# A change to a kernel

A Trainium2 kernel in raw Bass. Each change is traced through the code before it is run; then its result is given, and at the end why.

## The inputs

From the reference program:

~~~python
kernel_name = 'mk_xattn_ffn_d1_seqx_r2_6e580a'
~~~

The reference program's inputs, by name, type and shape:

~~~text
x: float32 [4, 2048, 512]
ctx_1024: float32 [4, 154, 512]
L0_xattn_Wq: float32 [512, 512]
L0_xattn_bq: float32 [512]
L0_xattn_Wk: float32 [512, 512]
L0_xattn_bk: float32 [512]
L0_xattn_Wv: float32 [512, 512]
L0_xattn_bv: float32 [512]
L0_xattn_Wo: float32 [512, 512]
L0_xattn_bo: float32 [512]
L0_ffn_w1: float32 [2048, 512]
L0_ffn_conv_w: float32 [2048, 1, 3]
L0_ffn_conv_b: float32 [2048]
L0_ffn_w2: float32 [512, 2048]
~~~

## The kernel

This version passes the check below. Parts that the changes do not touch are left out, as marked.

~~~python
from contextlib import ExitStack
import concourse.bass as bass
from concourse import mybir
ALU = mybir.AluOpType
ACT = mybir.ActivationFunctionType
AX = mybir.AxisListType
F32 = mybir.dt.float32
F16 = mybir.dt.float16
F8 = mybir.dt.float8e4
P = 128
HALF = 1536.0
ROUND = 1.5 * 2.0 ** 23
WS = 256.0
# ... lines 14 to 17 left out
def build(nc, x, ctx_in, Wq, bq, Wk, bk, Wv, bv, Wo, bo, w1, conv_w, conv_b, w2, out):
    NBATCH, L, D = x.shape
    S = ctx_in.shape[1]
    CH = w1.shape[0]
    HD = 32
    NG = D // P
    J = P // HD
    H = NG * J
    KT = D // P
    CT = CH // P
    TB = 512
    TT = TB // P
    BPB = L // TB
    NB = NBATCH * BPB
# ... lines 32 to 35 left out
    PAIR = 2 * S
# ... lines 37 to 39 left out
    xf = x.rearrange("b l d -> (b l) d")
    of = out.rearrange("b l d -> (b l) d")
# ... lines 42 to 44 left out
    fx_d = nc.dram_tensor("fx_scratch", (3 * NB + 1, D), F32).ap()
    def at(t, per, k):
        return t * per + k
    with ExitStack() as ctx:
        def sb(name, shape, dt):
            return ctx.enter_context(nc.sbuf_tensor(name, shape, dt))
        def sem(name):
            return ctx.enter_context(nc.semaphore(name))
# ... lines 53 to 68 left out
        csum2 = sb("csum2", [1, D], F16)
# ... lines 70 to 72 left out
        kB = sb("kB", [P, NG, J * S], F16)
# ... lines 74 to 83 stand in the diff
        xqT = sb("xqT", [P, KT, TB], F16)
        srow = sb("srow", [P, TB], F32)
        h = sb("h", [P, CT // 2, TB, 2], F32)
        GW = TB + 2
# ... lines 88 to 96 left out
        st1 = sb("st1", [P, TT, 6], F32)
        mv1 = sb("mv1", [P, TT, 2], F32)
        nw1 = sb("nw1", [P, 4, TT], F32)
        nb1 = sb("nb1", [P, TT], F32)
        st2 = sb("st2", [P, TT, 6], F32)
        mv2 = sb("mv2", [P, TT, 2], F32)
# ... lines 103 to 109 stand in the diff
        negm = sb("negm", [P, TT, H], F16)
        negmT = sb("negmT", [H, TB], F16)
        ps = ctx.enter_context(nc.psum_tensor("ps", [P, 8, 512], F32))
        A = [ps[:, i, :] for i in range(6)]
        F = [ps[:, 6 + i, :] for i in range(2)]
        TURN = [A[0], A[1], A[4], A[5]]
        OT = [A[5], A[4], F[0], F[1]]
        OB = [A[4], A[5], F[0], F[1]]
# ... lines 118 to 131 left out
        fhq = xnf[:, 896:1024].bitcast(F16)[:, 0:CT * NF].rearrange("p (c t) -> p c t", c=CT)
# ... lines 133 to 135 left out
        fmv = xnf[0:N3, 1160:1162]
# ... lines 137 to 142 stand in the diff
            if s == NB:
                return A[4 + i % 2]
# ... lines 145 to 150 stand in the diff
            bank = A[4] if k < 2 else A[5] if s == NB - 1 else F[0]
            return bank.bitcast(F16)[:, (k % 2) * TB:(k % 2 + 1) * TB]
        def row_bank(s):
            return F[0] if s == NB - 1 else A[2]
# ... lines 155 to 158 left out
        def hlq(i):
            return osb[:, i, :].bitcast(F16)[:, 0:2 * D:2]
# ... lines 161 to 188 left out
        su_tp = sem("su_tp")
# ... lines 190 to 206 left out
        w_bias = sem("w_bias")
# ... lines 208 to 214 stand in the diff
        xt_ok = sem("xt_ok")
        xth = sem("xth")
        xtl = sem("xtl")
        q_ok = sem("q_ok")
        qh_ok = sem("qh_ok")
        ql_ok = sem("ql_ok")
        q_in = sem("q_in")
        sq_ok = sem("sq_ok")
        mx_ok = sem("mx_ok")
        mt_ok = sem("mt_ok")
        mtc = sem("mtc")
        m_in = sem("m_in")
# ... lines 227 to 232 left out
        ah_ok = sem("ah_ok")
# ... lines 234 to 239 stand in the diff
        dgs_ok = sem("dgs_ok")
# ... lines 241 to 244 left out
        fx_out = [sem("fx_out_even"), sem("fx_out_odd")]
# ... lines 246 to 263 left out
        r2c = sem("r2c")
# ... lines 265 to 268 left out
        out_ok = sem("out_ok")
        stored = sem("stored")
# ... lines 271 to 286 left out
        TAP = Share((0, 1, 2, 3, 4, 5, 6, 8, 9, 10, 11, 12, 13, 14, 15), last=(0, 2, 3, 5, 6, 8, 9, 11, 12, 14))
        SCALE = Share(tuple(range(CT)), last_but_one=(0, 1, 3, 4, 6, 7, 9, 10, 12, 14), last=(1, 4, 7, 10, 12, 14))
        EARLY = 4
# ... lines 290 to 295 stand in the diff
            a = 3 * KT + 3 * (u // 2) + 2 * (u % 2)
# ... lines 297 to 305 left out
        def _(sp):
# ... lines 307 to 310 left out
            for i, W in enumerate((Wk, Wq, Wv, Wo)):
# ... lines 312 to 316 left out
            sp.wait_ge(bias_ok, 3)
# ... lines 318 to 328 stand in the diff
                sp.dma_start(w1nat[:, c], w1.rearrange("(c p) k -> p c k", p=P)[:, c]).then_inc(w_in[k], 16)
# ... lines 330 to 333 left out
            def store_v(b):
                if b < 0:
                    for bb in range(NBATCH):
                        sp.dma_start(v_d[bb * S + P:(bb + 1) * S, :], vsb[bb * HD:bb * HD + S1, V_AT[0], :]).then_inc(v_out[0], 16)
                else:
                    sp.dma_start(v_d[b * S:b * S + P, :], vsb[:, V_AT[b + 1], :]).then_inc(v_out[1], 16)
            def fetch_kb(b):
                for j in range(J):
                    sp.dma_start(kB[j * HD:(j + 1) * HD, :, j * S:(j + 1) * S],
                                 kh_d[j * HD:(j + 1) * HD, :, bass.ds(b * S, S)]).then_inc(kb_in, 16)
            def fetch_k(b):
                for j in range(J):
                    for part, src_d in enumerate((kh_d, kh_d, kl_d)):
                        sp.dma_start(kst[part * HD:(part + 1) * HD, j:H:J, 0:S],
                                     src_d[j * HD:(j + 1) * HD, :, bass.ds(b * S, S)]).then_inc(kv_in, 16)
            def fetch_v(b):
                sp.dma_start(va[:, :, 0:HD], v_d[bass.ds(b * S, P), :].rearrange("s (h d) -> s h d", h=H)).then_inc(kv_in, 16)
                for j in range(J):
                    sp.dma_start(vt[j * HD:j * HD + S1, :, j * HV:j * HV + HD],
                                 v_d[bass.ds(b * S + P, S1), :].rearrange("s (g j d) -> s g j d", g=NG, j=J)[:, :, j, :]
                                 ).then_inc(kv_in, 16)
            def slot(s, m, batch_of):
                do_q, do_a, do_f, do_m = stages(s)
# ... lines 357 to 370 stand in the diff
                    store_v(-1)
# ... lines 372 to 374 left out
                elif do_q:
                    if s >= 3:
# ... lines 377 to 384 stand in the diff
                        sp.wait_ge(pv_ok, at(s, NS, NS))
# ... lines 386 to 393 left out
                if do_q:
# ... lines 395 to 398 left out
                    for j in range(J):
                        for part, which in enumerate((0, 1, 0)):
                            sp.dma_start(qs[part * HD:(part + 1) * HD, j:H:J, :],
                                         qhl[j * HD:(j + 1) * HD, which, :, :]).then_inc(q_in, 16)
                if s == -1:
                    sp.wait_ge(su_kvh, 2 * NG + 3)
# ... lines 405 to 418 stand in the diff
                    for b in (2, 3):
                        sp.wait_ge(su_kvh, 2 * NG + 2 + b)
                        store_v(b)
                if s == NB:
                    for q in fx_out:
                        sp.wait_ge(q, 16 * NB)
                    sp.wait_ge(xqt_ok, KT * NB)
                    for bb in range(NBATCH):
                        sp.dma_start(fxr[9 * bb:9 * bb + 9, :], fx_d[12 * bb:12 * bb + 9, :]).then_inc(fx_in, 16)
                        sp.dma_start(fx2[3 * bb:3 * bb + 3, :], fx_d[12 * bb:12 * bb + 9, :].rearrange("(m r) d -> m r d", r=3)[:, 1, :]
                                     ).then_inc(fx_in, 16)
                if s == NB + 1:
                    sp.wait_ge(stored, 64 * (NB - 1))
                    sp.wait_ge(fx_dve, 26)
                    for bb in range(NBATCH):
                        sp.dma_start(of.rearrange("(n t) d -> n t d", t=TB)[4 * bb:4 * bb + 3, TB - 1, :],
                                     fx2[3 * bb:3 * bb + 3, :]).then_inc(stored, 16)
# ... lines 436 to 442 stand in the diff
            sp.wait_ge(stored, 64 * (NB - 1) + 16 * NBATCH + 16 * TT)
        @block.gpsimd
        def _(pool):
# ... lines 446 to 482 left out
            for j in range(J):
                gp.memset(vt[j * HD:j * HD + S1, :, j * HV + HD:(j + 1) * HV], 1.0).then_inc(const_ok, 1)
                one_by_one()
            gp.memset(kst[3 * HD:3 * HD + 1, :, 0:S], 1.0).then_inc(const_ok, 1)
            one_by_one()
# ... lines 488 to 494 stand in the diff
                        pool.wait_ge(fx_dve, 3)
                        gp.tensor_tensor(fnw[:, 1:2], fnw[:, 0:1], mhalf[0:N3, 0:1], ALU.pow).then_inc(fx_pw, 1)
                    if do_f and c in TAP.pool(s):
                        pool.wait_ge(c1_ok, at(s, CT, c + 1 - CT))
                        right = g[:, c % 4, 2:TB + 2]
                        gp.tensor_tensor(right, right, cw[:, c, 2:3].to_broadcast([P, TB]), ALU.mult).then_inc(c2m_ok, 1)
                        pool.wait_ge(c2m_ok, TAP.done(s, c))
                        gp.tensor_tensor(hc(c), hc(c), right, ALU.add).then_inc(c2p_ok, 1)
                def scaled(tiles):
# ... lines 504 to 512 stand in the diff
            slots(slot)
        @block.tensor
        def _(pe):
            mm, tp = nc.tensor.matmul, nc.tensor.transpose
            pe.wait_ge(const_ok, 1)
            for _ in range(WARM):
                mm(F[0], onesh[:, 0:P], onesh[:], start=True, stop=True)
# ... lines 520 to 551 left out
            for u in range(2 * NG):
# ... lines 553 to 562 left out
                cols = slice(half * PAIR, (half + 1) * PAIR)
# ... lines 564 to 580 left out
            def v_main(b, ns=range(len(V_TERMS) + 1)):
                bank = A[4 + (b == 2)]
# ... lines 583 to 593 left out
            def w1_turn(c):
# ... lines 595 to 599 left out
                bank = halves(F[c % 2], 512)
# ... lines 601 to 609 left out
            def w2_turn(c):
# ... lines 611 to 616 left out
                bank = halves(A[4 + c % 2], 512)
# ... lines 618 to 627 left out
            def slot(s, m, batch_of):
                do_q, do_a, do_f, do_m = stages(s)
# ... lines 630 to 633 left out
                def score(i):
                    gi, j = divmod(i, J + 1)
                    bank = A[i % 2]
                    if i < 2:
# ... lines 638 to 644 stand in the diff
                        pe.wait_ge(e_ok, at(s, NS, i - 1))
                    first = m == 0
                    if j < J:
                        hh = gi * J + j
                        r = mm(bank, kst[:, hh, 0:P], qs[0:3 * HD + 1, hh, :], start=True, stop=True)
                        if first:
                            r = mm(bank[:, 0:S], identh[:], maskk[:], start=False, stop=True, skip_group_check=True)
# ... lines 652 to 750 left out
                def project_out(i, k):
                    if i == 0 and k != 1:
                        pe.wait_ge(al_ok, at(s, NG, max(k + 1, 2)))
                    bank = OB[i]
                    for a, part in ((0, ah), (0, al), (1, ah)):
                        mm(bank, part(k)[:, i * P:(i + 1) * P], WoT[:, a, k, :], start=k == 0 and a == 0 and part is ah, stop=False)
                    if k == KT - 1:
                        mm(bank, onesh[0:2, 0:P], brow[:], start=False, stop=True).then_inc(op_ok, 1)
                def query_scores(i, k):
# ... lines 760 to 766 left out
                    if n >= 2:
                        pe.wait_ge(mx_ok, at(s, 16, 16 + n - 1))
                    masked = mq == 0 and i < 2
                    for half in range(2):
                        bank = A[2 * (n % 2) + half][:, 0:PAIR]
                        r = mm(bank, qhl[:, 0, k, i * P:(i + 1) * P], kB[:, k, half * PAIR:(half + 1) * PAIR],
                               start=True, stop=not masked)
# ... lines 774 to 791 stand in the diff
                        r.then_inc(xqt_ok, 1)
                def spread_row():
                    pe.wait_ge(dgs_ok, at(s, 1, 1))
                    if s == NB - 1:
                        pe.wait_ge(r2c, at(s, 1, 0))
                    for i in range(TT):
                        r = mm(row_bank(s)[:, i * P:(i + 1) * P], qm1[:, 0, i:i + 1].to_broadcast([P, P]), identf[:], start=True, stop=True)
# ... lines 799 to 811 left out
                def mm2(i, cs=range(CT)):
                    bank = ybank(s, i)
                    if cs[0] == 0:
                        if i == 0:
                            pe.wait_ge(hq_ok, at(s, CT, -CT))
                        if do_a and s != NB - 1:
                            if i < 3:
                                pe.wait_ge(x2_ok, at(s, TT, (1, 2, 4)[i]))
                            else:
                                pe.wait_ge(out_ok, at(s, 4, 2 - 8))
                        elif s == NB and i >= 2:
                            pe.wait_ge(out_ok, at(s, 4, i - 1 - 8))
                        mm(bank, negh[0:1, :], csum2[:], start=True, stop=False)
                    for c in cs:
                        r = mm(bank, hq(c)[:, i * P:(i + 1) * P], w2T[:, c, :], start=False, stop=c == CT - 1)
                    if cs[-1] == CT - 1:
                        r.then_inc(y_ok, 1)
# ... lines 829 to 896 left out
                for n in range(0 if s == NB - 1 else TT * NG):
                    if do_q:
# ... lines 899 to 902 left out
                        w2_colsum(n)
# ... lines 904 to 913 stand in the diff
                        mm(ybank(s, i), negh[0:1, :], csum2[:], start=True, stop=False)
# ... lines 915 to 919 left out
                                r.then_inc(y_ok, 1)
# ... lines 921 to 927 stand in the diff
                    spread_row()
# ... lines 929 to 932 left out
        def _(act):
            def copy(o, i, **kw):
                return nc.scalar.activation(o, i, ACT.Copy, **kw)
            n = 0
            for k in range(KT):
                for half in range(2):
                    act.wait_ge(su_tp, n + 1)
                    copy(ctxT[:, 0, k, half * PAIR:(half + 1) * PAIR], TURN[n % 4][:, 0:PAIR]).then_inc(su_hi, 1)
                    n += 1
            def weight_high(n):
                w, k = divmod(n - 2 * KT, KT)
                WT, ws = ((WkT, WS), (WqT, QS), (WvT, WS), (WoT, WS))[w]
                act.wait_ge(su_tp, n + 1)
                copy(WT[:, 0, k, :], TURN[n % 4][:, :], scale=ws).then_inc(su_hi, 1)
# ... lines 947 to 957 left out
            def v_copy(b):
                bank = A[5] if b in (-1, 2) else A[4]
# ... lines 960 to 988 left out
            def slot(s, m, batch_of):
                do_q, do_a, do_f, do_m = stages(s)
# ... lines 991 to 995 left out
                def neighbours(c):
                    first = G0 + (c % 4) * GW
                    last = first + TB
# ... lines 999 to 1005 left out
                def tap0(c):
# ... lines 1007 to 1010 left out
                    nc.scalar.activation(hc(c), g[:, c % 4, 0:TB], ACT.Identity, bias=cb[:, c:c + 1],
                                         scale=cw[:, c, 0:1]).then_inc(c0_ok, 1)
# ... lines 1013 to 1018 left out
                def srow_copy():
                    act.wait_ge(sr_ok, at(s, 1, 1))
                    copy(srow[:], row_bank(s)).then_inc(src, 1)
                def rounded(c):
# ... lines 1023 to 1027 left out
                    copy(hq(c), hc(c), bias=HALF).then_inc(hq_ok, 1)
                def rounded_late(c):
                    act.wait_ge(u_ok if c in SCALE.pool(s - 1) else v_ok, SCALE.done(s - 1, c))
                    copy(hq(c), hc(c), bias=HALF).then_inc(hq_ok, 1)
                def normalise1(first):
                    if first == 0:
                        act.wait_ge(ln1, at(s, 7, 14))
                    if first:
                        pass
                    elif do_a:
                        act.wait_ge(xt_ok, at(s, KT, KT))
# ... lines 1039 to 1058 stand in the diff
                if s == -1:
                    for u in range(2 * NG):
# ... lines 1061 to 1068 left out
                for c in range(CT + 1):
                    if s == NB and c == 8:
                        act.wait_ge(fx_dve, 12)
                        nc.scalar.activation(fxq, fxr, ACT.Copy, bias=HALF, scale=fq[:, 3:4]).then_inc(fx_act, 1)
                    if s == NB and c == 11:
                        act.wait_ge(fx_pe, 2)
                        copy(fxT.rearrange("p k t -> p (k t)"), halves(A[0], KT * N3)).then_inc(fx_act, 1)
                        copy(fsr, A[1][:, 0:N3]).then_inc(fx_act, 1)
# ... lines 1077 to 1085 left out
                    if do_m and s != NB + 1:
                        for k in range(EARLY + 2 * c, min(EARLY + 2 * c + 2, CT)):
                            rounded_late(k)
# ... lines 1089 to 1096 stand in the diff
                    if do_f and do_a and c > LASTU:
                        for k in SILUS[c - LASTU - 1]:
                            silu(k)
                    if do_f and not do_a and c >= 4:
                        silu(c - 4)
                if do_f:
# ... lines 1103 to 1117 left out
                if s == NB:
                    act.wait_ge(fx_dve, 25)
                    copy(fhq, fh, bias=HALF).then_inc(fx_act, 1)
                if do_q:
                    for k in range(NG):
                        q_high(k)
                if s == -1:
# ... lines 1125 to 1133 stand in the diff
                if do_f:
                    r2_copy()
                if s == 1:
# ... lines 1137 to 1145 stand in the diff
                        rounded(c)
# ... lines 1147 to 1161 stand in the diff
                if do_a:
# ... lines 1163 to 1168 left out
        def _(dve):
# ... lines 1170 to 1172 left out
            ve.tensor_scalar(osb[0:1, 0:3, :], osb[0:1, 0:3, :], WS, None, ALU.mult).then_inc(bias_ok, 1)
# ... lines 1174 to 1178 left out
            ve.tensor_tensor(bl[:, 1:3], osb[0:1, 1:3, :], kvrow[0:1, :, :], ALU.subtract).then_inc(bias_ok, 1)
# ... lines 1180 to 1203 left out
            def w_abssum(w, i):
                dve.wait_ge(w_in[i], 16 * (w + 1))
                ve.tensor_reduce(wsum[:, i * 4:(i + 1) * 4], w_part(i).rearrange("p (c k) -> p c k", k=D), AX.X, ALU.add,
                                 apply_absolute_value=True).then_inc(w_abs, 1)
# ... lines 1208 to 1223 left out
            def w1_bias():
                dve.wait_ge(w_cs, 1)
                ve.tensor_copy(bias1[:], F[0][:, 0:CT]).then_inc(w_bias, 1)
            def rsqrt(sem_, s_off, per, base, nw):
                ve.tensor_tensor(nw[:, 2, :], nw[:, 1, :], nw[:, 1, :], ALU.mult).then_inc(sem_, 1)
                dve.wait_ge(sem_, at(s_off, per, base + 1))
                ve.scalar_tensor_tensor(out=nw[:, 3, :], in0=nw[:, 2, :], scalar=-0.5, in1=nw[:, 0, :],
                                        op0=ALU.mult, op1=ALU.mult).then_inc(sem_, 1)
                dve.wait_ge(sem_, at(s_off, per, base + 2))
                ve.scalar_tensor_tensor(out=nw[:, 2, :], in0=nw[:, 3, :], scalar=1.5, in1=nw[:, 1, :],
                                        op0=ALU.add, op1=ALU.mult).then_inc(sem_, 1)
                dve.wait_ge(sem_, at(s_off, per, base + 3))
            def slot(s, m, batch_of):
# ... lines 1237 to 1244 stand in the diff
                    dve.wait_ge(ln1, at(s, 7, 8))
                    ve.memset(tick[:], 0.0)
                    for i in range(TT):
                        r = ve.bn_aggr(mv1[:, i, :], st1[:, i, :])
                    r.then_inc(ln1, 1)
                    dve.wait_ge(ln1, at(s, 7, 9))
                    ve.tensor_scalar(nw1[:, 0, :], mv1[:, :, 1], EPS, None, ALU.add).then_inc(ln1, 1)
                def norm1():
# ... lines 1253 to 1256 left out
                    ve.scalar_tensor_tensor(out=nb1[:], in0=mv1[:, :, 0], scalar=-1.0, in1=nw1[:, 2, :],
                                            op0=ALU.mult, op1=ALU.mult).then_inc(ln1, 1)
                def dequant(c):
                    if c >= 4:
                        dve.wait_ge(c2p_ok if c - 4 in TAP.pool(s) else c2_ok, TAP.done(s, c - 4))
                    if c == 0:
                        dve.wait_ge(src, at(s, 1, 0))
                    dve.wait_ge(h1_ok, at(s, CT, c + 1 - CT))
                    ve.scalar_tensor_tensor(out=g[:, c % 4, 1:TB + 1], in0=F[(c + 1) % 2], scalar=bias1[:, c:c + 1],
                                            in1=srow[:], op0=ALU.add, op1=ALU.mult).then_inc(g_ok, 1)
# ... lines 1267 to 1329 left out
                def taps(c):
                    dve.wait_ge(c0_ok, at(s, CT, c + 1 - CT))
                    ve.scalar_tensor_tensor(out=hc(c), in0=g[:, c % 4, 1:TB + 1], scalar=cw[:, c, 1:2],
                                            in1=hc(c), op0=ALU.mult, op1=ALU.add).then_inc(c1_ok, 1)
                    if c in TAP.dve(s):
                        dve.wait_ge(c1_ok, at(s, CT, c + 1 - CT))
                        ve.scalar_tensor_tensor(out=hc(c), in0=g[:, c % 4, 2:TB + 2], scalar=cw[:, c, 2:3],
                                                in1=hc(c), op0=ALU.mult, op1=ALU.add).then_inc(c2_ok, 1)
                def absmax(k):
                    dve.wait_ge(si_ok, at(s, CT, 8 * (k + 1) - CT))
                    ve.tensor_reduce((pm, r2)[k][:], h[:, 4 * k:4 * k + 4].rearrange("p a t e -> p t a e"), AX.XY, ALU.max,
                                     apply_absolute_value=True).then_inc(pm_ok, 1)
# ... lines 1342 to 1344 left out
                def absmax_last(a, b, o):
                    dve.wait_ge(si_ok, at(s, CT, 2 * b - CT))
                    ve.tensor_reduce(o[:], h[:, a:b].rearrange("p a t e -> p t a e"), AX.XY, ALU.max,
                                     apply_absolute_value=True).then_inc(pm_ok, 1)
# ... lines 1349 to 1364 left out
                def x_low(k):
                    dve.wait_ge(xth, at(s, KT, KT + k + 1))
                    ve.tensor_tensor(hl[:, 1, k, :], A[k], hl[:, 0, k, :], ALU.subtract).then_inc(xtl, 1)
                def q_low(k):
                    dve.wait_ge(qh_ok, at(s, NG, NG + k + 1))
                    ve.scalar_tensor_tensor(out=qhl[:, 1, k, :], in0=A[k], scalar=bqc[:, k:k + 1], in1=qhl[:, 0, k, :],
                                            op0=ALU.add, op1=ALU.subtract).then_inc(ql_ok, 1)
                def attention(k):
                    dve.wait_ge(pv_ok, at(s, NS, (J + 1) * (k + 1)))
                    ve.reciprocal(rz[:, k], opair(k)[:, :, :, HD]).then_inc(rz_ok, 1)
# ... lines 1375 to 1380 left out
                    ve.tensor_tensor(osb[:, k, :].rearrange("p (u e d) -> p u e d", u=2, d=HD), opair(k)[:, :, :, 0:HD],
                                     rz[:, k].unsqueeze(3).to_broadcast([P, 2, 2 * J, HD]), ALU.mult).then_inc(at_ok, 1)
                def at_low(k):
                    dve.wait_ge(ah_ok, at(s, NG, k + 1))
                    ve.tensor_tensor(al(k), OT[k], ah(k), ALU.subtract).then_inc(al_ok, 1)
                def residual(i):
# ... lines 1387 to 1405 stand in the diff
                def scaled(c):
# ... lines 1407 to 1449 stand in the diff
                            weight_low(n)
                        k_low(u)
                        if u in (2, 3):
                            norm1_part(2 * (u - 2))
                            norm1_part(2 * (u - 2) + 1)
# ... lines 1455 to 1459 left out
                    ve.tensor_scalar(bqc[:], bqc[:], QS, None, ALU.mult).then_inc(bias_ok, 1)
                for c in range(CT + 2):
# ... lines 1462 to 1470 left out
                    if s == NB and c in (10, 12, 14, 16):
                        result((c - 10) // 2)
                    if s == NB and c == 3:
                        fix_stats()
                    if s == NB and c == 7:
# ... lines 1476 to 1494 stand in the diff
                    if do_a and c in (4, 7, 10, 14):
# ... lines 1496 to 1516 left out
                if do_f and do_a:
                    absmax(1)
                    merge()
# ... lines 1520 to 1534 stand in the diff
                        if s == -1:
                            w_abssum(0, k)
                        q_low(k)
# ... lines 1538 to 1543 stand in the diff
                        scaled(c)
                    result(2)
                    for c in SCALE.dve(s)[3:]:
                        scaled(c)
                    result(3)
# ... lines 1549 to 1580 left out
~~~

## The check

Each version is built for the chip and then run in the instruction-level simulator with its race detector on. The run must end, and the outputs must be finite and agree with the reference within bounds. A version can fail by a data race, a semaphore race, a deadlock, NaN or inf, wrong values, a read of memory that it has not written, or a refusal by the build. The simulator fills memory that was never written with NaN and refuses most reads of bytes that still belong to an earlier tile. The race detector takes semaphore waits and drains, with what follows from them, as order. Queue order serves between TensorE's matmuls and transposes, except in the row-tile case below; on another engine it does not order a compute instruction's write after an earlier compute instruction's read, whatever the distance. It also counts as data races, when nothing orders them, two engines on one PSUM bank and 32-partition quadrant, reads included; two matmuls from different row tiles of one tiling mode into one bank and quadrant; and two Pool instructions in which different Q7 cores both read or both write the same 16 partitions, the cores being counted from each operand's start partition. A wait on an engine's compute instruction covers its earlier compute instructions. Most reads of SBUF or PSUM bytes last written under another tensor's name are refused, padding included.

## Change 1, to the kernel above

~~~diff
--- before.py
+++ after.py
@@ -74,10 +74,10 @@
         kst = sb("kst", [3 * HD + 1, H, SA], F16)
         va = sb("va", [P, H, HV], F32)
         vt = sb("vt", [P, NG, J * HV], F32)
-        xr = sb("xr", [P, 4, TT, D], F32)
+        xr = sb("xr", [P, 5, TT, D], F32)
         xn = sb("xn", [P, TT, D], F32)
         hl = sb("hl", [P, 2, KT, TB], F16)
-        qhl = sb("qhl", [P, 2, NG, TB], F16)
+        qhl = hl
         qs = sb("qs", [P, H, TB], F16)
         pexp = sb("pexp", [P, 3, TB], F32)
         osb = sb("osb", [P, NG, TB], F32)
@@ -103,7 +103,7 @@
         nw2 = sb("nw2", [P, 4, TT], F32)
         qm1 = sb("qm1", [P, 4, TT], F32)
         qm2 = sb("qm2", [P, 4, TT], F32)
-        qx = sb("qx", [P, 3, TT], F32)
+        qx = sb("qx", [P, TT], F32)
         qb = sb("qb", [P, 2, TT], F32)
         tick = sb("tick", [P, 1], F32)
         s2 = sb("s2", [P, 2, TT], F32)
@@ -137,6 +137,8 @@
         fnw = xnf[0:N3, 1164:1168]
         fq = xnf[0:N3, 1168:1172]
         fm2 = xnf[0:NF, 1176:1181]
+        def ring(t):
+            return xr[:, (t + 4) % 5]
         def ybank(s, i):
             if s == NB - 1:
                 return A[i]
@@ -145,6 +147,8 @@
             if s == NB + 1:
                 return (A[4], A[5], A[3], F[1])[i]
             return YB[i]
+        def centred(i):
+            return xn[:, 2 + i % 2, :]
         def halves(bank, n):
             return bank.bitcast(F16)[:, 0:n]
         def xq_half(s, k):
@@ -208,7 +212,7 @@
         csum_ok = sem("csum_ok")
         kb_in = sem("kb_in")
         kv_in = sem("kv_in")
-        x_in = sem("x_in")
+        x_in = [sem("x_in_even"), sem("x_in_odd")]
         ln1 = sem("ln1")
         pw1 = sem("pw1")
         xn_ok = sem("xn_ok")
@@ -234,6 +238,10 @@
         al_ok = sem("al_ok")
         op_ok = sem("op_ok")
         x2_ok = sem("x2_ok")
+        bn_ok = sem("bn_ok")
+        ag_ok = sem("ag_ok")
+        zx_ok = sem("zx_ok")
+        za_ok = sem("za_ok")
         ln2 = sem("ln2")
         pw2 = sem("pw2")
         xq_ok = sem("xq_ok")
@@ -290,6 +298,8 @@
         def score_tiles(c):
             n = LASTU + 1
             return range(NS * c // n, NS * (c + 1) // n) if c < n else range(0)
+        MM2_LAST = [range(2 * n, 2 * n + 2) for n in range(7)] + [range(14, 15), range(15, 16)]
+        LATE = (TT - 1) * P
         TURNS = 2 * KT + 4 * KT
         WARM = 15
         def turns_ahead(u):
@@ -318,11 +328,10 @@
             low = hqb[0:1, 0:3, :]
             sp.dma_start(brow[1:2, :], low[:, 0]).then_inc(biaslo_in, 16)
             sp.dma_start(kvrow[1:2, :, :], low[:, 1:3]).then_inc(biaslo_in, 16)
-            def load_x(t, ring):
-                sp.dma_start(xr[:, ring], xf[bass.ds(t * TB, TB), :].rearrange("(i p) d -> p i d", p=P)
-                             ).then_inc(x_in, 16)
-            sp.wait_ge(su_tp, 2 * KT)
-            load_x(0, 0)
+            def load_x(t):
+                sp.dma_start(ring(t), xf[bass.ds(t * TB, TB), :].rearrange("(i p) d -> p i d", p=P)
+                             ).then_inc(x_in[t % 2], 16)
+            load_x(0)
             for k in range(NG):
                 sp.wait_ge(su_tp, 3 * KT + k * KT)
                 c = slice(k * CG, (k + 1) * CG)
@@ -357,14 +366,14 @@
                 def store_rows(rows=range(TT)):
                     for i in rows:
                         sp.wait_ge(out_ok, at(s, 4, i + 1 - 8))
-                        sp.dma_start(of[bass.ds((s - 2) * TB + i * P, P), :], xr[:, (m + 2) % 4, i, :]).then_inc(stored, 16)
+                        sp.dma_start(of[bass.ds((s - 2) * TB + i * P, P), :], ring(s - 2)[:, i, :]).then_inc(stored, 16)
                 if s == -1:
                     for q in k_out:
                         sp.wait_ge(q, 64)
                     sp.wait_ge(const_ok, CONSTS)
                     fetch_kb(0)
                     fetch_k(0)
-                    load_x(1, 1)
+                    load_x(1)
                     sp.wait_ge(su_kvh, 2 * NG + 1)
                     store_v(0)
                     sp.wait_ge(su_kvh, 2 * NG + 2)
@@ -377,8 +386,8 @@
                         sp.wait_ge(stored, at(s, 64, -128))
                     if s == 1:
                         sp.wait_ge(su_kv, 2 * NG + 1 + NBATCH)
-                    if s != 0:
-                        load_x(s + 1, (m + 1) % 4)
+                    if s + 2 < NB:
+                        load_x(s + 2)
                     if m == BPB - 1:
                         sp.wait_ge(sq_ok, at(s, 16, 16))
                         fetch_kb(batch_of + 1)
@@ -405,14 +414,15 @@
                     store_v(1)
                 if do_a:
                     sp.wait_ge(x2_ok, at(s, TT, TT))
-                    sp.dma_start(fx_d[bass.ds(3 * s, 2), :], xr[P - 2:P, m, TT - 1, :]).then_inc(fx_out[m % 2], 16)
+                    sp.dma_start(fx_d[bass.ds(3 * s, 2), :], ring(s)[P - 2:P, TT - 1, :]).then_inc(fx_out[m % 2], 16)
                     sp.dma_start(fx_d[3 * NB:3 * NB + 1, :] if s == 0 else fx_d[bass.ds(3 * s - 1, 1), :],
-                                 xr[0:1, m, 0, :]).then_inc(fx_out[m % 2], 16)
+                                 ring(s)[0:1, 0, :]).then_inc(fx_out[m % 2], 16)
                 if do_m and do_a:
                     store_rows(range(2 if late_results(s) else TT))
                 if do_q:
-                    sp.wait_ge(mtc, at(s, 1, 2))
-                    sp.dma_start(qs[3 * HD:3 * HD + 1, :, :], negmT[:]).then_inc(m_in, 16)
+                    for n, cols in enumerate((slice(0, LATE), slice(LATE, TB))):
+                        sp.wait_ge(mtc, at(s, 2, 3 + n))
+                        sp.dma_start(qs[3 * HD:3 * HD + 1, :, cols], negmT[:, cols]).then_inc(m_in, 16)
                 if late_results(s):
                     store_rows(range(2, TT))
                 if s == -1:
@@ -436,7 +446,7 @@
                     for i in range(TT):
                         sp.wait_ge(out_ok, at(s, 4, i + 1 - 8))
                         sp.dma_start(of[(s - 2) * TB + i * P:(s - 2) * TB + (i + 1) * P, :],
-                                     xr[:, (m + 2) % 4, i, :]).then_inc(stored, 16)
+                                     ring(s - 2)[:, i, :]).then_inc(stored, 16)
                 elif s == NB:
                     store_rows()
             slots(slot)
@@ -488,7 +498,7 @@
             def slot(s, m, batch_of):
                 do_q, do_a, do_f, do_m = stages(s)
                 for c in range(CT):
-                    if do_q and c == 5:
+                    if do_q and c == 0:
                         pool.wait_ge(ln1, at(s, 7, 10))
                         gp.tensor_tensor(nw1[:, 1, :], nw1[:, 0, :], mhalf[:], ALU.pow).then_inc(pw1, 1)
                     if s == NB and c == 4:
@@ -504,9 +514,9 @@
                     for c in tiles:
                         gp.tensor_tensor(hc(c), hc(c), r2[:], ALU.mult).then_inc(u_ok, 1)
                 if do_a:
-                    pool.wait_ge(ln2, at(s, 14, 3))
+                    pool.wait_ge(ln2, at(s, 10, 1))
                     gp.tensor_tensor(nw2[:, 1, :], nw2[:, 0, :], mhalf[:], ALU.pow).then_inc(pw2, 1)
-                    pool.wait_ge(ln2, at(s, 14, 14))
+                    pool.wait_ge(ln2, at(s, 10, 10))
                 if do_f:
                     pool.wait_ge(r2c, at(s, 1, 0))
                     scaled(SCALE.pool(s))
@@ -638,7 +648,7 @@
                         if i == 0:
                             pe.wait_ge(mx_ok, at(s, 16, 16))
                             pe.wait_ge(q_in, at(s, 192, 192))
-                            pe.wait_ge(m_in, at(s, 16, 16))
+                            pe.wait_ge(m_in, at(s, 32, 32))
                             if batch is not None:
                                 pe.wait_ge(kv_in, at(batch, 272, 272))
                     else:
@@ -774,18 +784,21 @@
                         if masked:
                             r = mm(bank, identh[:], maskq[:, i].unsqueeze(1).to_broadcast([P, 2, S]), start=False, stop=True)
                     r.then_inc(sq_ok, 1)
-                def turn_maxima():
-                    pe.wait_ge(mx_ok, at(s, 16, 32))
-                    bank = halves(A[0], TB)
-                    for i in range(TT):
+                def turn_maxima(tiles):
+                    last = tiles[-1] == TT - 1
+                    pe.wait_ge(mx_ok, at(s, 16, 16 + NG * (tiles[-1] + 1)))
+                    if not last and do_f:
+                        pe.wait_ge(r2c, at(s, 1, 0))
+                    bank = halves(A[0] if last else F[0], TB)
+                    for i in tiles:
                         r = tp(bank[0:H, i * P:(i + 1) * P], negm[:, i, :], identh[:])
                     r.then_inc(mt_ok, 1)
                 def turn_xq(ks):
                     for k in ks:
                         if k == 0:
                             pe.wait_ge(xq_ok, at(s, TT, TT))
-                        if k == 2 and do_f and s != NB - 1:
-                            pe.wait_ge(r2c, at(s, 1, 0))
+                        if k == 2 and do_q:
+                            pe.wait_ge(mtc, at(s, 2, 3))
                         bank = xq_half(s, k)
                         for i in range(TT):
                             r = tp(bank[:, i * P:(i + 1) * P], hlq(i)[:, k * P:(k + 1) * P], identh[:])
@@ -904,10 +917,14 @@
                     if do_a and do_m:
                         if n < 4:
                             mm2(2, range(8 + 2 * n, 10 + 2 * n))
-                        elif n < 12:
-                            mm2(3, range(2 * n - 8, 2 * n - 6))
-                    if do_a and n >= 12:
-                        turn_xq((n - 12,))
+                        elif n < 13:
+                            mm2(3, MM2_LAST[n - 4])
+                    if n == 13:
+                        turn_maxima(range(0, TT - 1))
+                    if do_a and n in (13, 14):
+                        turn_xq((n - 13,))
+                    if do_a and n == 15:
+                        turn_xq((2, 3))
                 if s == NB + 1:
                     pe.wait_ge(out_ok, at(s, 4, 4 - 12))
                     for i in range(TT):
@@ -921,7 +938,7 @@
                 if s == NB:
                     fix_mm2()
                 if do_q:
-                    turn_maxima()
+                    turn_maxima(range(TT - 1, TT))
                 if s == -1:
                     v_main(3)
                 if do_a and s != NB - 1:
@@ -1039,20 +1056,24 @@
                         if s != 0:
                             act.wait_ge(op_ok, at(s, TT, 0))
                     for i in range(first, first + 2):
-                        nc.scalar.activation(xn[:, i, :], xr[:, (m + 1) % 4, i, :], ACT.Identity, bias=nb1[:, i:i + 1],
+                        nc.scalar.activation(xn[:, i, :], ring(s + 1)[:, i, :], ACT.Identity, bias=nb1[:, i:i + 1],
                                              scale=nw1[:, 2, i:i + 1]).then_inc(xn_ok, 1)
                 def x_high(k):
                     act.wait_ge(xt_ok, at(s, KT, KT + k + 1))
                     if k == 0 and do_a:
-                        act.wait_ge(q_ok, at(s, NG, NG))
+                        act.wait_ge(q_in, at(s, 192, 192))
+                        act.wait_ge(sq_ok, at(s, 16, 16))
                     copy(hl[:, 0, k, :], A[k]).then_inc(xth, 1)
                 def q_high(k):
-                    act.wait_ge(q_ok, at(s, NG, NG + k + 1))
-                    if k == 0 and do_a:
-                        act.wait_ge(q_in, at(s, 192, 192))
+                    act.wait_ge(q_ok, at(s, NG, 2 * NG))
                     if s == -1 and k == 0:
                         act.wait_ge(bias_ok, 4)
                     nc.scalar.activation(qhl[:, 0, k, :], A[k], ACT.Identity, bias=bqc[:, k:k + 1]).then_inc(qh_ok, 1)
+                def centre(i):
+                    act.wait_ge(ag_ok, at(s, TT, i + 1))
+                    if i >= 2:
+                        act.wait_ge(za_ok, at(s, TT, i - 1))
+                    nc.scalar.activation(centred(i), ring(s)[:, i, :], ACT.Identity, bias=mv2[:, i, 0:1], scale=-1.0).then_inc(zx_ok, 1)
                 def at_high(k):
                     act.wait_ge(ot_ok, at(s, NG, k + 1))
                     copy(ah(k), OT[k]).then_inc(ah_ok, 1)
@@ -1089,8 +1110,8 @@
                     if do_f and c >= 1:
                         neighbours(c - 1)
                         tap0(c - 1)
-                    if do_q and do_a and c in (10, 11):
-                        normalise1(2 * (c - 10))
+                    if do_q and do_a and c in (9, 10):
+                        normalise1(2 * (c - 9))
                     if do_q and c == LASTU + 1:
                         for k in range(KT):
                             x_high(k)
@@ -1125,9 +1146,11 @@
                     v_copy(1)
                     for i in range(KT):
                         w_round(0, i)
-                if s == 0:
-                    for i in range(KT):
+                for i in range(TT):
+                    if s == 0:
                         w2_half(i)
+                    if do_a:
+                        centre(i)
                 if s == 1:
                     for c in range(CT // 2):
                         w2_copy(c)
@@ -1137,9 +1160,9 @@
                     for c in range(CT // 2, CT):
                         w2_copy(c)
                 if do_a:
-                    act.wait_ge(ln2, at(s, 14, 14))
+                    act.wait_ge(ln2, at(s, 10, 10))
                     for i in range(TT):
-                        nc.scalar.activation(hlq(i), xr[:, m, i, :], ACT.Identity, bias=qb[:, 1, i:i + 1],
+                        nc.scalar.activation(hlq(i), ring(s)[:, i, :], ACT.Identity, bias=qb[:, 1, i:i + 1],
                                              scale=qm1[:, 3, i:i + 1]).then_inc(xq_ok, 1)
                 if do_f and s != NB - 1:
                     for c in range(EARLY if do_a else CT):
@@ -1147,15 +1170,18 @@
                 if s == 1:
                     act.wait_ge(w_cs, 2)
                     copy(csum2[:], F[1][0:1, :]).then_inc(csum_ok, 1)
-                if do_a:
-                    for k in range(KT):
+                if do_q:
+                    act.wait_ge(mt_ok, at(s, 2, 3))
+                    if do_a:
+                        act.wait_ge(m_in, at(s, 32, 32))
+                    copy(negmT[:, 0:LATE], halves(F[0], TB)[0:H, 0:LATE]).then_inc(mtc, 1)
+                for k in range(KT):
+                    if do_a:
                         act.wait_ge(xqt_ok, at(s, KT, k + 2 - k % 2))
                         copy(xqT[:, k, :], xq_half(s, k)).then_inc(xqc, 1)
-                if do_q:
-                    act.wait_ge(mt_ok, at(s, 1, 2))
-                    if do_a:
-                        act.wait_ge(m_in, at(s, 16, 16))
-                    copy(negmT[:], halves(A[0], TB)[0:H, :]).then_inc(mtc, 1)
+                    if do_q and k == KT - 2:
+                        act.wait_ge(mt_ok, at(s, 2, 4))
+                        copy(negmT[:, LATE:TB], halves(A[0], TB)[0:H, LATE:TB]).then_inc(mtc, 1)
                 if s == -1:
                     v_copy(2)
                     v_copy(3)
@@ -1237,8 +1263,8 @@
                 do_q, do_a, do_f, do_m = stages(s)
                 def norm1_part(i):
                     if i == 0:
-                        dve.wait_ge(x_in, at(s, 16, 32))
-                    r = ve.bn_stats(st1[:, i, :], xr[:, (m + 1) % 4, i, :])
+                        dve.wait_ge(x_in[(s + 1) % 2], 16 * ((s + 1) // 2 + 1))
+                    r = ve.bn_stats(st1[:, i, :], ring(s + 1)[:, i, :])
                     if i == TT - 1:
                         r.then_inc(ln1, 1)
                 def norm1_stats():
@@ -1387,19 +1413,20 @@
                     if i == 0 and do_m:
                         dve.wait_ge(fx_out[m % 2], at(s, 16, -16 * (m % 2)))
                     dve.wait_ge(op_ok, at(s, TT, i + 1))
-                    ve.scalar_tensor_tensor(out=xr[:, m, i, :], in0=OB[i], scalar=1.0 / WS, in1=xr[:, m, i, :],
+                    ve.scalar_tensor_tensor(out=ring(s)[:, i, :], in0=OB[i], scalar=1.0 / WS, in1=ring(s)[:, i, :],
                                             op0=ALU.mult, op1=ALU.add).then_inc(x2_ok, 1)
                     dve.wait_ge(x2_ok, at(s, TT, i + 1))
-                    ve.bn_stats(st2[:, i, :], xr[:, m, i, :])
-                    ve.tensor_reduce(qx[:, 0, i:i + 1], xr[:, m, i, :], AX.X, ALU.max)
-                    r = ve.tensor_reduce(qx[:, 1, i:i + 1], xr[:, m, i, :], AX.X, ALU.min)
-                    if i == TT - 1:
-                        r.then_inc(ln2, 1)
+                    ve.bn_stats(st2[:, i, :], ring(s)[:, i, :]).then_inc(bn_ok, 1)
+                    dve.wait_ge(bn_ok, at(s, TT, i + 1))
+                    ve.bn_aggr(mv2[:, i, :], st2[:, i, :]).then_inc(ag_ok, 1)
+                def centred_max(i):
+                    dve.wait_ge(zx_ok, at(s, TT, i + 1))
+                    ve.tensor_reduce(qx[:, i:i + 1], centred(i), AX.X, ALU.max, apply_absolute_value=True).then_inc(za_ok, 1)
                 def maximum(i, k):
                     n = i * NG + k
                     dve.wait_ge(sq_ok, at(s, 16, 16 + n + 1))
                     if n == 0 and do_a:
-                        dve.wait_ge(mt_ok, at(s, 1, 1))
+                        dve.wait_ge(mt_ok, at(s, 2, 2))
                     banks = ps[:, 2 * (n % 2):2 * (n % 2) + 2, 0:PAIR].rearrange("p b (e s) -> p b e s", s=S)
                     ve.tensor_reduce(negm[:, i, k * J:(k + 1) * J].rearrange("p (b e) -> p b e", b=2), banks,
                                      AX.X, ALU.max, negate=True).then_inc(mx_ok, 1)
@@ -1407,43 +1434,35 @@
                     dve.wait_ge(r2c, at(s, 1, 0))
                     ve.tensor_tensor(hc(c), hc(c), r2[:], ALU.mult).then_inc(v_ok, 1)
                 def norm2():
-                    dve.wait_ge(ln2, at(s, 14, 1))
-                    ve.memset(tick[:], 0.0)
-                    for i in range(TT):
-                        r = ve.bn_aggr(mv2[:, i, :], st2[:, i, :])
-                    r.then_inc(ln2, 1)
-                    dve.wait_ge(ln2, at(s, 14, 2))
+                    dve.wait_ge(ag_ok, at(s, TT, TT))
                     ve.tensor_scalar(nw2[:, 0, :], mv2[:, :, 1], EPS, None, ALU.add).then_inc(ln2, 1)
-                    ve.tensor_tensor(qx[:, 0, :], qx[:, 0, :], mv2[:, :, 0], ALU.subtract)
-                    ve.tensor_tensor(qx[:, 1, :], mv2[:, :, 0], qx[:, 1, :], ALU.subtract).then_inc(ln2, 1)
-                    dve.wait_ge(ln2, at(s, 14, 4))
-                    ve.tensor_tensor(qx[:, 2, :], qx[:, 0, :], qx[:, 1, :], ALU.max).then_inc(ln2, 1)
                 def quantise():
                     dve.wait_ge(pw2, at(s, 1, 1))
-                    rsqrt(ln2, s, 14, 5, nw2)
+                    rsqrt(ln2, s, 10, 1, nw2)
                     if s != 0:
                         dve.wait_ge(sr_ok, at(s, 1, 0))
-                    ve.tensor_tensor(qm1[:, 0, :], qx[:, 2, :], nw2[:, 2, :], ALU.mult).then_inc(ln2, 1)
-                    dve.wait_ge(ln2, at(s, 14, 9))
+                    dve.wait_ge(za_ok, at(s, TT, TT))
+                    ve.tensor_tensor(qm1[:, 0, :], qx[:], nw2[:, 2, :], ALU.mult).then_inc(ln2, 1)
+                    dve.wait_ge(ln2, at(s, 10, 5))
                     ve.tensor_scalar(qm1[:, 1, :], qm1[:, 0, :], EPS, None, ALU.max).then_inc(ln2, 1)
-                    dve.wait_ge(ln2, at(s, 14, 10))
+                    dve.wait_ge(ln2, at(s, 10, 6))
                     ve.reciprocal(qm1[:, 2, :], qm1[:, 1, :]).then_inc(ln2, 1)
                     ve.tensor_scalar(qm1[:, 0, :], qm1[:, 1, :], mw[:, 0, 3:4], None, ALU.mult).then_inc(dgs_ok, 1)
-                    dve.wait_ge(ln2, at(s, 14, 11))
+                    dve.wait_ge(ln2, at(s, 10, 7))
                     ve.scalar_tensor_tensor(out=qm1[:, 3, :], in0=qm1[:, 2, :], scalar=QMAX, in1=nw2[:, 2, :],
                                             op0=ALU.mult, op1=ALU.mult).then_inc(ln2, 1)
-                    dve.wait_ge(ln2, at(s, 14, 12))
+                    dve.wait_ge(ln2, at(s, 10, 8))
                     ve.scalar_tensor_tensor(out=qb[:, 0, :], in0=mv2[:, :, 0], scalar=-1.0, in1=qm1[:, 3, :],
                                             op0=ALU.mult, op1=ALU.mult).then_inc(ln2, 1)
-                    dve.wait_ge(ln2, at(s, 14, 13))
+                    dve.wait_ge(ln2, at(s, 10, 9))
                     ve.tensor_scalar(qb[:, 1, :], qb[:, 0, :], HALF, None, ALU.add).then_inc(ln2, 1)
                 def result(i):
                     if i == 0 and not do_a:
                         dve.wait_ge(fx_out[m % 2], at(s, 16, -16 * (m % 2)))
                     dve.wait_ge(y_ok, at(s, TT, i + 1 - 2 * TT))
                     bank = ybank(s, i)
-                    ve.scalar_tensor_tensor(out=xr[:, (m + 2) % 4, i, :], in0=bank, scalar=s2[:, m % 2, i:i + 1],
-                                            in1=xr[:, (m + 2) % 4, i, :], op0=ALU.mult, op1=ALU.add).then_inc(out_ok, 1)
+                    ve.scalar_tensor_tensor(out=ring(s - 2)[:, i, :], in0=bank, scalar=s2[:, m % 2, i:i + 1],
+                                            in1=ring(s - 2)[:, i, :], op0=ALU.mult, op1=ALU.add).then_inc(out_ok, 1)
                 if s == -1:
                     for u in range(2 * NG):
                         for n in turns_ahead(u):
@@ -1476,19 +1495,23 @@
                         fix_quantise()
                     if s == NB and c == 14:
                         fix_conv()
-                    if do_f:
-                        if c < CT:
-                            dequant(c)
-                        if c >= 2:
-                            taps(c - 2)
-                    if do_q and do_a and 2 <= c < 2 + TT:
-                        norm1_part(c - 2)
-                    if do_q and do_a and c == 6:
+                    if do_q and do_a and c == 0:
+                        norm1_part(0)
+                    if do_q and do_f and c == 13:
+                        x_low(0)
+                        x_low(1)
+                    if do_f and c < CT:
+                        dequant(c)
+                    if do_q and do_a and c == 1:
+                        for i in range(1, TT):
+                            norm1_part(i)
                         norm1_stats()
-                    if do_q and do_a and c == 8:
+                    if do_q and do_a and c == 2:
                         norm1()
+                    if do_f and c >= 2:
+                        taps(c - 2)
                     if do_q and c == 13:
-                        for k in range(KT):
+                        for k in range(2 if do_f else 0, KT):
                             x_low(k)
                     if s == 0 and c == 13:
                         w_scales(1)
@@ -1520,15 +1543,16 @@
                 if do_a:
                     residual(0)
                     residual(1)
+                    centred_max(0)
                     residual(2)
+                    centred_max(1)
+                    residual(3)
+                    norm2()
                 if do_f:
                     scales2()
                 if do_a:
-                    residual(3)
-                    norm2()
-                if do_a and do_m:
-                    result(0)
-                if do_a:
+                    centred_max(2)
+                    centred_max(3)
                     quantise()
                 if do_q:
                     for k in range(NG):
@@ -1538,6 +1562,7 @@
                 if s == -1:
                     w_scales(0)
                 if do_a and do_m:
+                    result(0)
                     result(1)
                 if s == NB - 1:
                     for c in SCALE.dve(s)[:3]:
~~~

### Trace

1. Hunks in order.
 - xr grows to 5 slots, `qhl = hl`, and qx shrinks to [P, TT].
 - `ring(t)` and `centred(i)` (xn rows 2 and 3) are added.
 - x_in becomes an even/odd pair. bn_ok, ag_ok, zx_ok and za_ok are new, with MM2_LAST and LATE = 384.
 - SP: load_x moves a slot earlier; stores and fix-up rows go through ring; negmT is sent in two pieces, with two mtc waits.
 - Pool: the norm1 power moves to c = 0; ln2 now has 10 ticks.
 - PE: m_in is 32 per slot. turn_maxima is split, with tiles 0-2 into F[0] and tile 3 into A[0]. turn_xq(2) waits on mtc. The n loop is rescheduled.
 - ACT: x_high and q_high get new waits; centre is added; normalise1 moves; negmT is copied in two parts.
 - DVE: residual, centred_max, norm2, quantise, result and the early norm1/x_low are reordered.

2. Space. xr gains 4·512·4 = 8192 bytes per partition. The lost qhl frees 2·4·512·2 = 8192, and qx loses 32 bytes. Growth is not positive.

3. Ring slots. `(t + 4) % 5` gives tile 0 slot 4, tile 1 slot 0, tile 2 slot 1, tile 3 slot 2, tile 4 slot 3, tile 5 slot 4. Could a load overwrite a row still being stored?
 - `load_x(s + 2)` replaces tile s-3.
 - `stored` must be at(s, 64, -128) = 64(s-2), which means tiles 0..s-3 are all stored. At s = 3 that is 64, tile 0.
 - Tile 0 is loaded without the su_tp wait, but into the new slot 4. Slots 0 to 3 are first loaded at s = -1, 0, 1 and 2. Slot 0 still follows su_tp; slot 2 still follows the su_kv wait.
 No overlap appears in the printed lines.

4. x_in. DVE waits `16 * ((s + 1) // 2 + 1)` on parity (s+1)%2: 16 on even at s = -1, 16 on odd at s = 0, 32 on even at s = 1. Could load 2 fill the wait meant for load 0? SP reaches slot 0 only after mtc of slot -1, which follows the maxima and so norm1's x_in wait. The increments are separated.

5. `qhl = hl`. Could q_high overwrite hl while projections still read it? `act.wait_ge(q_ok, at(s, NG, 2 * NG))` requires all four projections of the slot; at s = -1 that is 4. q_low follows qh_ok, so it inherits this. In the other direction, x_high at k = 0 waits q_in 192 and sq_ok 16 at s = 0, covering the qs DMAs and query_scores of slot -1. x_low follows xth. The alias is ordered both ways.

6. centred buffers. centre(2) rewrites row 2 after za_ok 1, and centre(3) rewrites row 3 after za_ok 2. PE's transposes of xn were already awaited by x_high on ACT through xt_ok. normalise1 of the next slot waits ln1 14, a DVE tick issued after the earlier centred_max. `mean - x` followed by absolute maximum equals the old max(max-mean, mean-min). Values and order hold.

7. ln2. norm2 gives 1. rsqrt with base 1 gives 2, 3, 4. The quantise ticks run 5 to 10, with waits on 5, 6, 7, 8 and 9. Pool waits 1 and 10, and ACT waits 10. za_ok TT guards qx. The counts agree.

8. result(0) now comes after q_low. mm2(3) waits `out_ok` at(s, 4, 2 - 8), which result(1) supplies, before the maxima loop as earlier. MM2_LAST covers n = 4..12: seven pairs make 0..13, then 14 and 15. All 16 chunks are issued once.

9. Split maxima in a normal slot. mx_ok needed: 16+4·3 = 28 for the first part, 32 for the second. At s = -1 these are 12 and 16. mt_ok: ACT waits 1 then 2 at s = -1, and DVE at s = 0 waits at(0,2,2) = 2. The F[0] part waits r2c where do_f holds, and mx_ok covers residual(2)'s read. m_in 2·16 = 32 agrees.

10. The guard on the first part. The loop is `for n in range(0 if s == NB - 1 else TT * NG):`, standing at the slot body's own level. In it the new lines are `if n == 13:` and `turn_maxima(range(0, TT - 1))`. Neighbours test `if do_q:` and `if do_a and n in (13, 14)`; this one tests only n. The removed call stood under `if do_q:` after the loop, and the surviving last-tile call still does. Is there a slot that runs the loop without do_q?
 - s = NB - 1 has an empty range.
 - The same PE function contains `if s == NB + 1:` and `if s == NB: fix_mm2()`, after the loop, so slots NB and NB+1 pass through it with n = 0..15.

11. Is do_q false at s = NB? do_q loads and normalises tile s+1 via ring(s+1), and tiles end at NB-1. `stages` is left out, but slot NB has no tile NB+1: the x_in wait at s = NB would need a tile never loaded, since `if s + 2 < NB` stops loads. Maxima therefore come from slots -1..NB-2: NB slots of 16 give mx_ok a total of 16·NB.

12. At s = NB, n = 13, PE executes `pe.wait_ge(mx_ok, at(s, 16, 16 + NG * (tiles[-1] + 1)))`: 16·NB + 16 + 4·3 = 16·NB + 28. Only DVE's maximum() increments mx_ok, and none remains. Does anything skip the call? Lines 899 to 902 are left out, but they stand between `if do_q:` and w2_colsum; the printed lines show no skip for slot NB. PE would stop there. fix_mm2 and the mm2 turns of slot NB+1 come after it on PE's queue, so their results never arrive. DVE, ACT and SP then wait on them, SP finally on `stored`.

13. Weighing. Rings, alias, centring and tick counts close. The unguarded n == 13 call is a wait above the semaphore's greatest value, certain on every schedule once slot NB is reached. No race was found in the printed lines before it. The forecast is a hang on PE at slot NB; the residual doubt is the hidden `stages` and lines 899 to 902.

Verdict before the run: it deadlocks (chance of passing: 9 in 100).

### Result

The version deadlocked.

~~~text
DeadlockException: Deadlock detected!
simulate(): machine quiescent with 6 timeline(s) still parked — deadlock:
  Core 0: PE is stuck at I-11527 (EventSemaphore, just before kernel.py:794): mx_ok (Sem150) is 256 and must be >= 284. Everything found on this core that adds to it has run; DVE I-19757 (TensorReduce, kernel.py:1431) is the last in program order.
  Core 0: ACT is stuck at I-20161 (EventSemaphore, just after kernel.py:952): barrier_Pool_Activation_PE_DVE_SP_release (Sem97) is 0 and must be >= 1. PL I-20170 (EventSemaphore) would add 4, but comes 1 instruction after I-20169, where PL is stuck.
  Core 0: PL is stuck at I-20169 (EventSemaphore, just after kernel.py:515): barrier_Pool_Activation_PE_DVE_SP_gather (Sem96) is 1 and must be >= 4. PE I-20162 (Drain, just after kernel.py:935) would add 1, but comes 93 instructions after I-11527, where PE is stuck; 2 more instructions would add to it.
  Core 0: SP is stuck at I-717 (DMACopy, kernel.py:444): fx_dve (Sem179) is 25 and must be >= 26. DVE I-20145 (TensorScalarPtr, kernel.py:1354) would add 1, but DVE is stuck at it.
  Core 0: DVE is stuck at I-20145 (TensorScalarPtr, kernel.py:1354): fx_pe (Sem182) is 5 and must be >= 6. PE I-11548 (Matmult, kernel.py:730) would add 1, but comes 20 instructions after I-11527, where PE is stuck.
~~~

## Trying a fix

Step 12 found this fault. PE's line gives mx_ok 256 = 16·16, needing 284 = 256 + 16 + 4·3, so NB is 16 and the call is slot NB's `turn_maxima(range(0, TT - 1))`. Its `if n == 13:` must also test `do_q`, like the last-tile call.

~~~diff
--- before.py
+++ after.py
@@ -920,5 +920,5 @@
                         elif n < 13:
                             mm2(3, MM2_LAST[n - 4])
-                    if n == 13:
+                    if do_q and n == 13:
                         turn_maxima(range(0, TT - 1))
                     if do_a and n in (13, 14):
~~~

With `do_q` tested, slots NB and NB + 1 issue no first-part transposes, and PE should reach the fix-up matmul that adds fx_pe 6; DVE and SP can then follow. Slots -1 to NB - 2 keep both mt_ok ticks, and no space total moves. The remaining risk is a fault in the closing slots that the hang hid, or a bank conflict involving left-out F[0] users. The fix-up code itself is unchanged, so passing is likely. Chance of passing: 87 in 100.

The patched version passed the check.

The run confirms that PE no longer stops at slot NB and that the slots behind it, the fix-up and the closing stores end clean; the patched version was not run on a chip. The patch cures the fault: it drops a call that had no maxima to turn, adds no wait, and gives up no part of the change. No other printed place needs mending. The change's other hunks passed only together.

## Why change 1 failed

The rule comes from the code and the message: a wait above the greatest value a semaphore reaches never ends, whatever the schedule. Before the change, `turn_maxima()` stood under `if do_q:` after the loop, so it waited for maxima only in slots that make them. The Trainium skill's page on debugging hangs names unsatisfiable semaphore waits as a usual cause, so a chip would hang too (not run).

The trace in hindsight. The forecast was right. Steps 10 to 12 decided it.

Step 12 is false on the chain behind PE. It says "DVE, ACT and SP then wait on them, SP finally on `stored`". SP is parked on `fx_dve`, a wait that stands before the last one on `stored`, and ACT has reached the closing barrier.

Step 11 is false where it says that do_q loads tile s+1. After the change SP issues `load_x(s + 2)` under `elif do_q:`; only the normalising uses `ring(s + 1)`. Its conclusion about slot NB holds all the same.

Steps 11 and 12 leaned on the left-out `stages` and the lines near `w2_colsum`. The count in the message and the stuck wait settle both: no maxima in slot NB, and no skip of the call. The patched version adds only the guard and passes.

To carry over. When a call is moved out of a stage-guarded block into a loop that also runs in the final pipeline slots, check that its new guard still excludes slots without producers, by computing its wait there against the semaphore's final total.
